# Bounding how many row-scatter DMAs are in flight in the GpSimd block of across_batch

A Trainium2 kernel in raw Bass, reviewed for correctness before it was run.

## The reference

~~~python
import numpy as np
import jax
import jax.numpy as jnp
def _softmax(x, axis=-1):
    return jax.nn.softmax(x, axis=axis)
def _gelu(x):
    return jax.nn.gelu(x, approximate=True)
def _silu(x):
    return jax.nn.silu(x)
def _sigmoid(x):
    return jax.nn.sigmoid(x)
def _layernorm(x, axis=-1, eps=1e-05):
    m = jnp.mean(x, axis=axis, keepdims=True)
    v = jnp.var(x, axis=axis, keepdims=True)
    return (x - m) / jnp.sqrt(v + eps)
def _scatter_add(tgt, idx, src, axis=0):
    return tgt.at[idx].add(src)
def _segment_sum(src, seg, n):
    return jax.ops.segment_sum(src, seg, n)
kernel_name = 'mk_recurrent_d2_jaxref_r8_880052'
def setup_inputs(seed: int=0):
    np.random.seed(seed)
    _w = jnp.asarray
    def _L0_attn_setup():
        import math
        import jax, jax.numpy as jnp
        import numpy as np
        H = 32
        NOPE = 64
        ROPE = 64
        VD = 128
        QHD = NOPE + ROPE
        KVR = 32
        EPS = 1e-06
        def _yarn_cos_sin(seq_len, dim=ROPE, base=10000.0, factor=128.0, beta_fast=32.0, beta_slow=1.0, orig_max=1024, mscale=1.0, mscale_all_dim=1.0):
            def corr_dim(r):
                return dim * math.log(orig_max / (r * 2 * math.pi)) / (2 * math.log(base))
            low = max(math.floor(corr_dim(beta_fast)), 0)
            high = min(math.ceil(corr_dim(beta_slow)), dim - 1)
            hi = high + 0.001 if low == high else float(high)
            ramp = np.clip((np.arange(dim // 2, dtype=np.float32) - low) / (hi - low), 0.0, 1.0)
            inv_freq_mask = 1.0 - ramp
            freq_extra = 1.0 / base ** (np.arange(0, dim, 2, dtype=np.float32) / dim)
            freq_inter = freq_extra / factor
            inv_freq = freq_inter * (1.0 - inv_freq_mask) + freq_extra * inv_freq_mask
            t = np.arange(seq_len, dtype=np.float32)
            freqs = np.outer(t, inv_freq)
            emb = np.concatenate([freqs, freqs], axis=-1)
            def gm(s, m):
                return 1.0 if s <= 1 else 0.1 * m * math.log(s) + 1.0
            ms = gm(factor, mscale) / gm(factor, mscale_all_dim)
            return (jnp.asarray(np.cos(emb) * ms), jnp.asarray(np.sin(emb) * ms))
        def _rmsnorm(x, w, eps=EPS):
            var = jnp.mean(jnp.square(x), axis=-1, keepdims=True)
            return x * jax.lax.rsqrt(var + eps) * w
        def _deinterleave(x):
            d = x.shape[-1]
            x = x.reshape(*x.shape[:-1], d // 2, 2)
            return jnp.concatenate([x[..., 0], x[..., 1]], axis=-1)
        def _rotate_half(x):
            d = x.shape[-1] // 2
            return jnp.concatenate([-x[..., d:], x[..., :d]], axis=-1)
        def _apply_rope(x, cos, sin):
            return x * cos + _rotate_half(x) * sin
        key = jax.random.key(seed)
        ks = jax.random.split(key, 6)
        B, S, D = (1, 256, 512)
        std = 0.02
        return {'x': jax.random.normal(ks[0], (B, S, D), dtype=jnp.float32), 'wq_a': jax.random.normal(ks[1], (128, D), dtype=jnp.float32) * std, 'q_a_ln_w': jnp.ones((128,), dtype=jnp.float32), 'wq_b': jax.random.normal(ks[2], (H * QHD, 128), dtype=jnp.float32) * std, 'wkv_a': jax.random.normal(ks[3], (KVR + ROPE, D), dtype=jnp.float32) * std, 'kv_a_ln_w': jnp.ones((KVR,), dtype=jnp.float32), 'wkv_b': jax.random.normal(ks[4], (H * (NOPE + VD), KVR), dtype=jnp.float32) * std, 'wo': jax.random.normal(ks[5], (D, H * VD), dtype=jnp.float32) * std}
    _L0_attn_in = _L0_attn_setup()
    def _L0_ffn_setup():
        import jax, jax.numpy as jnp
        import numpy as np
        IMAGE_START_POS = 34
        Q_START = IMAGE_START_POS + 72 + 1
        Q_END = -1
        LORA_ALPHA = 32
        LORA_RANK = 16
        SCALING = LORA_ALPHA / LORA_RANK
        key = jax.random.key(seed)
        ks = jax.random.split(key, 7)
        B_, S, D, O, E, R = (4, 256, 512, 512, 8, LORA_RANK)
        s = 0.02
        return {'x': jax.random.normal(ks[0], (B_, S, D), jnp.float32), 'W': jax.random.normal(ks[1], (O, D), jnp.float32) * s, 'b': jax.random.normal(ks[2], (O,), jnp.float32) * s, 'A': jax.random.normal(ks[3], (E, R, D), jnp.float32) * s, 'B': jax.random.normal(ks[4], (E, O, R), jnp.float32) * s, 'router_W': jax.random.normal(ks[5], (E, D), jnp.float32) * s, 'router_b': jax.random.normal(ks[6], (E,), jnp.float32) * s}
    _L0_ffn_in = _L0_ffn_setup()
    def _L1_attn_setup():
        import jax, jax.numpy as jnp
        import numpy as np
        B, C, L = (64, 64, 512)
        key = jax.random.key(seed)
        x = jax.random.normal(key, (B, C, L), dtype=jnp.float32)
        return {'x': x}
    _L1_attn_in = _L1_attn_setup()
    def _L1_ffn_setup():
        import jax, jax.numpy as jnp
        import numpy as np
        H, F, E, K = (512, 800, 8, 2)
        B, S = (1, 64)
        key = jax.random.key(seed)
        k0, k1, k2, k3, k4 = jax.random.split(key, 5)
        x = jax.random.normal(k0, (B, S, H), dtype=jnp.float32)
        gate_w = jax.random.normal(k1, (E, H), dtype=jnp.float32) * 0.02
        w1 = jax.random.normal(k2, (E, F, H), dtype=jnp.float32) * 0.02
        w3 = jax.random.normal(k3, (E, F, H), dtype=jnp.float32) * 0.02
        w2 = jax.random.normal(k4, (E, H, F), dtype=jnp.float32) * 0.02
        return {'x': x, 'gate_w': gate_w, 'w1': w1, 'w2': w2, 'w3': w3}
    _L1_ffn_in = _L1_ffn_setup()
    _d = {'L0_attn_x': _L0_attn_in['x'], 'L0_attn_wq_a': _L0_attn_in['wq_a'], 'L0_attn_q_a_ln_w': _L0_attn_in['q_a_ln_w'], 'L0_attn_wq_b': _L0_attn_in['wq_b'], 'L0_attn_wkv_a': _L0_attn_in['wkv_a'], 'L0_attn_kv_a_ln_w': _L0_attn_in['kv_a_ln_w'], 'L0_attn_wkv_b': _L0_attn_in['wkv_b'], 'L0_attn_wo': _L0_attn_in['wo'], 'L0_ffn_W': _L0_ffn_in['W'], 'L0_ffn_b': _L0_ffn_in['b'], 'L0_ffn_A': _L0_ffn_in['A'], 'L0_ffn_B': _L0_ffn_in['B'], 'L0_ffn_router_W': _L0_ffn_in['router_W'], 'L0_ffn_router_b': _L0_ffn_in['router_b'], 'L1_ffn_gate_w': _L1_ffn_in['gate_w'], 'L1_ffn_w1': _L1_ffn_in['w1'], 'L1_ffn_w2': _L1_ffn_in['w2'], 'L1_ffn_w3': _L1_ffn_in['w3']}
    _x0 = _d['L0_attn_x']
    _d['L0_attn_x'] = jax.random.normal(jax.random.fold_in(jax.random.key(seed), 1), (8, 256, 512), dtype=_x0.dtype)
    del _x0
    return _d
def reference(L0_attn_x, L0_attn_wq_a, L0_attn_q_a_ln_w, L0_attn_wq_b, L0_attn_wkv_a, L0_attn_kv_a_ln_w, L0_attn_wkv_b, L0_attn_wo, L0_ffn_W, L0_ffn_b, L0_ffn_A, L0_ffn_B, L0_ffn_router_W, L0_ffn_router_b, L1_ffn_gate_w, L1_ffn_w1, L1_ffn_w2, L1_ffn_w3):
    def _L0_attn_ref(x, wq_a, q_a_ln_w, wq_b, wkv_a, kv_a_ln_w, wkv_b, wo):
        import math
        import jax, jax.numpy as jnp
        import numpy as np
        H = 32
        NOPE = 64
        ROPE = 64
        VD = 128
        QHD = NOPE + ROPE
        KVR = 32
        EPS = 1e-06
        def _yarn_cos_sin(seq_len, dim=ROPE, base=10000.0, factor=128.0, beta_fast=32.0, beta_slow=1.0, orig_max=1024, mscale=1.0, mscale_all_dim=1.0):
            def corr_dim(r):
                return dim * math.log(orig_max / (r * 2 * math.pi)) / (2 * math.log(base))
            low = max(math.floor(corr_dim(beta_fast)), 0)
            high = min(math.ceil(corr_dim(beta_slow)), dim - 1)
            hi = high + 0.001 if low == high else float(high)
            ramp = np.clip((np.arange(dim // 2, dtype=np.float32) - low) / (hi - low), 0.0, 1.0)
            inv_freq_mask = 1.0 - ramp
            freq_extra = 1.0 / base ** (np.arange(0, dim, 2, dtype=np.float32) / dim)
            freq_inter = freq_extra / factor
            inv_freq = freq_inter * (1.0 - inv_freq_mask) + freq_extra * inv_freq_mask
            t = np.arange(seq_len, dtype=np.float32)
            freqs = np.outer(t, inv_freq)
            emb = np.concatenate([freqs, freqs], axis=-1)
            def gm(s, m):
                return 1.0 if s <= 1 else 0.1 * m * math.log(s) + 1.0
            ms = gm(factor, mscale) / gm(factor, mscale_all_dim)
            return (jnp.asarray(np.cos(emb) * ms), jnp.asarray(np.sin(emb) * ms))
        def _rmsnorm(x, w, eps=EPS):
            var = jnp.mean(jnp.square(x), axis=-1, keepdims=True)
            return x * jax.lax.rsqrt(var + eps) * w
        def _deinterleave(x):
            d = x.shape[-1]
            x = x.reshape(*x.shape[:-1], d // 2, 2)
            return jnp.concatenate([x[..., 0], x[..., 1]], axis=-1)
        def _rotate_half(x):
            d = x.shape[-1] // 2
            return jnp.concatenate([-x[..., d:], x[..., :d]], axis=-1)
        def _apply_rope(x, cos, sin):
            return x * cos + _rotate_half(x) * sin
        B, S, D = x.shape
        m = 0.1 * 1.0 * math.log(128.0) + 1.0
        softmax_scale = QHD ** (-0.5) * m * m
        q = _rmsnorm(x @ wq_a.T, q_a_ln_w) @ wq_b.T
        q = q.reshape(B, S, H, QHD)
        q_nope, q_pe = (q[..., :NOPE], q[..., NOPE:])
        ckv_kpe = x @ wkv_a.T
        ckv, k_pe = (ckv_kpe[..., :KVR], ckv_kpe[..., KVR:])
        kv = _rmsnorm(ckv, kv_a_ln_w) @ wkv_b.T
        kv = kv.reshape(B, S, H, NOPE + VD)
        k_nope, v = (kv[..., :NOPE], kv[..., NOPE:])
        cos, sin = _yarn_cos_sin(S)
        q_pe = _apply_rope(_deinterleave(q_pe), cos[None, :, None, :], sin[None, :, None, :])
        k_pe = _apply_rope(_deinterleave(k_pe), cos[None, :, :], sin[None, :, :])
        q_full = jnp.concatenate([q_nope, q_pe], axis=-1)
        k_full = jnp.concatenate([k_nope, jnp.broadcast_to(k_pe[:, :, None, :], (B, S, H, ROPE))], axis=-1)
        scores = jnp.einsum('bqhd,bkhd->bhqk', q_full, k_full) * softmax_scale
        causal = jnp.tril(jnp.ones((S, S), dtype=bool))
        scores = jnp.where(causal[None, None], scores, jnp.finfo(scores.dtype).min)
        attn = jax.nn.softmax(scores, axis=-1)
        out = jnp.einsum('bhqk,bkhd->bqhd', attn, v).reshape(B, S, H * VD)
        return out @ wo.T
    def _L0_ffn_ref(x, W, b, A, B, router_W, router_b):
        import jax, jax.numpy as jnp
        import numpy as np
        IMAGE_START_POS = 34
        Q_START = IMAGE_START_POS + 72 + 1
        Q_END = -1
        LORA_ALPHA = 32
        LORA_RANK = 16
        SCALING = LORA_ALPHA / LORA_RANK
        x_q = x[:, Q_START:Q_END, :]
        q = x_q.mean(axis=1)
        logits = q @ router_W.T + router_b
        routing = jax.nn.softmax(logits, axis=-1)
        base = x @ W.T + b
        t = jnp.einsum('bsd,erd->bser', x, A)
        lora = jnp.einsum('bser,eor,be->bso', t, B, routing) * SCALING
        return base + lora
    def _L1_attn_ref(x):
        import jax, jax.numpy as jnp
        import numpy as np
        B, C, L = (64, 64, 512)
        b, c, l = x.shape
        q = jnp.transpose(x, (2, 0, 1))
        scale = jnp.asarray(c, x.dtype) ** 0.5
        scores = jnp.einsum('lnc,lmc->lnm', q, q) / scale
        prob = jax.nn.softmax(scores, axis=-1)
        msg = jnp.einsum('lnm,lmc->lnc', prob, q)
        return x + jnp.transpose(msg, (1, 2, 0))
    def _L1_ffn_ref(x, gate_w, w1, w2, w3):
        import jax, jax.numpy as jnp
        import numpy as np
        H, F, E, K = (512, 800, 8, 2)
        B, S = (1, 64)
        b, s, h = x.shape
        xt = x.reshape(-1, h)
        T = xt.shape[0]
        logits = xt @ gate_w.T
        probs = jax.nn.softmax(logits, axis=-1)
        top_vals, top_idx = jax.lax.top_k(probs, K)
        top_vals = top_vals / jnp.sum(top_vals, axis=-1, keepdims=True)
        w_full = jnp.zeros((T, E), dtype=xt.dtype).at[jnp.arange(T)[:, None], top_idx].add(top_vals)
        h1 = jnp.einsum('th,efh->tef', xt, w1)
        h3 = jnp.einsum('th,efh->tef', xt, w3)
        act = jax.nn.silu(h1) * h3
        expert_out = jnp.einsum('tef,ehf->teh', act, w2)
        y = jnp.einsum('te,teh->th', w_full, expert_out)
        return y.reshape(b, s, h)
    x = L0_attn_x
    xn = _layernorm(x, axis=-1)
    s = _L0_attn_ref(xn, L0_attn_wq_a, L0_attn_q_a_ln_w, L0_attn_wq_b, L0_attn_wkv_a, L0_attn_kv_a_ln_w, L0_attn_wkv_b, L0_attn_wo)
    g = _silu(_L0_ffn_ref(xn, L0_ffn_W, L0_ffn_b, L0_ffn_A, L0_ffn_B, L0_ffn_router_W, L0_ffn_router_b))
    x = x + s * g
    xn = _layernorm(x, axis=-1)
    s = _L1_attn_ref(xn)
    g = _silu(_L1_ffn_ref(xn, L1_ffn_gate_w, L1_ffn_w1, L1_ffn_w2, L1_ffn_w3))
    x = x + s * g
    return x
_drawn_inputs = setup_inputs
def setup_inputs(seed=0):
    import zlib
    import numpy as np
    out = dict(_drawn_inputs(seed))
    spreads = {'L0_attn_q_a_ln_w': (1.0, 0.6), 'L0_attn_kv_a_ln_w': (1.0, 0.6)}
    factors = {'L0_attn_wq_a': 8.0,
     'L0_attn_wq_b': 8.0,
     'L0_attn_wkv_a': 6.703,
     'L0_attn_wkv_b': 6.364,
     'L0_attn_wo': 7.035,
     'L0_ffn_W': 7.728,
     'L0_ffn_b': 8.0,
     'L0_ffn_A': 8.0,
     'L0_ffn_B': 8.0,
     'L0_ffn_router_W': 8.0,
     'L0_ffn_router_b': 8.0,
     'L1_ffn_gate_w': 8.0,
     'L1_ffn_w1': 8.0,
     'L1_ffn_w2': 8.0,
     'L1_ffn_w3': 8.0}
    for name, (base, spread) in spreads.items():
        noise = np.random.default_rng([zlib.crc32(name.encode()), seed]).standard_normal(out[name].shape)
        drawn = base * np.exp(spread * noise) if base else spread * noise
        out[name] = jnp.asarray(drawn.astype(out[name].dtype))
    for name, factor in factors.items():
        out[name] = (out[name] * factor).astype(out[name].dtype)
    return out
~~~

## The kernel before

This version passed the check below.

Parts that the change does not touch are left out, as marked.

~~~python
import math
from contextlib import ExitStack
import numpy as np
import concourse.bass as bass
from concourse import mybir
F32 = mybir.dt.float32
F32R = mybir.dt.float32r
BF16 = mybir.dt.bfloat16
I32 = mybir.dt.int32
ALU = mybir.AluOpType
ACT = mybir.ActivationFunctionType
AX = mybir.AxisListType
ds = bass.ds
P = 128
NB, SEQ, D = 8, 256, 512
NT = NB * SEQ // P
KT_PER_D = D // P
H, NOPE, ROPE, VD, KVR, QR = 32, 64, 64, 128, 32, 128
KC = ROPE + KVR
QKW = QR + KC
NE, RANK = 8, 16
E, FF = 8, 800
FT = FF // P
FR = FF - FT * P
MSCALE = 0.1 * math.log(128.0) + 1.0
SCALE = (NOPE + ROPE) ** -0.5 * MSCALE * MSCALE
LORA_SCALE = 2.0
MEAN_FROM, MEAN_TO = 107, 255
LN_EPS, RMS_EPS = 1e-5, 1e-6
BIG = -1.0e30
HIGH, LOW = 0, 1
PASSES = ((HIGH, HIGH), (HIGH, LOW), (LOW, HIGH))
NBLK = 2 * NB * SEQ // P + E - 1
PT_RING = 8
EARLY_ROWS = NT - 2
XN_BUFS, GATE_BUFS = 4, 3
CONSTS = {}
# ... lines 38 to 44 left out
NCONST = _at
LAYER1_AT, LAYER2_AT = CONSTS["causal"][0], CONSTS["same_l"][0]
W13 = KT_PER_D * 2 * FF
SLOT = W13 + (FT + 1) * D
CHUNK = 2 * FF
CHUNKS = ([(k * 2 * FF, P, 2 * FF) for k in range(KT_PER_D)] +
          [(W13 + t * D, P, FT // 2 * D) for t in (0, FT // 2)] + [(W13 + FT * D, 3 * FR, D)])
REST_LOW = slice(0, FR)
REST_ALOW = slice(2 * FR, 3 * FR)
def shape_constants():
# ... lines 55 to 75 left out
    put("earlier_e", np.tile((e[None, :] < e[:, None]).reshape(1, -1), (P, 1)))
    put("tile_starts", np.tile([-1] + [P * k for k in range(1, 16)], (P, 1)))
    put("block_ids", np.tile(np.arange(NBLK), (P, 1)))
    put("by_parity", np.tile(np.concatenate([np.arange(0, NBLK + 1, 2), np.arange(1, NBLK + 1, 2)]), (P, 1)))
    put("fold4", p[:, None] % 32 == e[None, :])
    put("prefer", np.tile(E - e, (P, 1)))
# ... lines 82 to 93 left out
def build(nc, a, out):
    with ExitStack() as ctx:
        s = Stages(nc, ctx, a, out)
        def sb(scope, name, shape, dt=F32):
            return scope.enter_context(nc.sbuf_tensor(name, shape, dt))
# ... lines 99 to 111 left out
        s.bank = [ctx.enter_context(nc.psum_tensor(f"bank{i}", [P, 1024], F32)) for i in range(4)]
        s.zeros_ready, s.blank = s.sem("zeros_ready"), s.sem("blank")
        s.x1 = nc.dram_tensor("x_after_layer1", [NB * SEQ, D], F32, kind="Internal").ap()
        s.gates = nc.dram_tensor("gates", [NB * SEQ, D], F32, kind="Internal").ap()
        s.gates_stored = [s.sem(f"gates_stored{i}") for i in range(GATE_BUFS)]
        s.messages = nc.dram_tensor("layer2_attention", [NB * SEQ, D], F32, kind="Internal").ap()
        s.xs = nc.dram_tensor("rows_by_expert", [NBLK * P, D], F32, kind="Internal").ap()
        s.ys = nc.dram_tensor("results_by_row", [NBLK * P, D], F32, kind="Internal").ap()
# ... lines 120 to 154 left out
class Stages:
# ... lines 156 to 166 left out
    def sem(self, name):
        taken = self.semaphores.enter_context(self.nc.semaphore(name))
# ... lines 169 to 182 left out
def first_stage(s):
# ... lines 184 to 187 left out
    XN = s.carve(XN_BUFS, D)
    wqkv = s.carve(KT_PER_D, QKW)
    A = s.carve(KT_PER_D, P)
# ... lines 191 to 202 left out
    QKA = s.carve(NT, QKW)
    wo = s.carve(2, 2, D)
    W = s.carve(KT_PER_D, D)
    B = s.carve(D)
    G = s.carve(GATE_BUFS, D)
# ... lines 208 to 221 left out
    GROUPS = ((0, 1), (1, 2)) + tuple((t, t + 2) for t in range(2, NT, 2))
    LASTG = len(GROUPS) - 1
    FOLD_AFTER = (8, 11)
# ... lines 225 to 232 left out
    MEANS, LOGITS, MAXED, EXPS, SPREAD, RT_PS = range(1, 7)
# ... lines 234 to 547 left out
def attention(s):
    nc, sem, psum, const, ident = s.nc, s.sem, s.psum, s.const, s.ident
    X = s.X
    s.at = s.keep
    QT = s.carve(2, H, P)
    Pr = s.carve(4, 4, SEQ)
    PT = s.PT
    OT = s.OT
# ... lines 556 to 576 left out
    LAST = NB - 1
    PRO = 8
# ... lines 579 to 831 left out
            hf = three[1] // 4 % 2
            sc.activation(OT[:, HIGH, 4 * P * hf:4 * P * hf + 4 * P], psum(7), ACT.Copy).then_inc(o_out, 1)
        if m in (5, 13) and not (first and m == 5) or (not live and m == 3):
            tile = b * 2 - 1 if m in (5, 3) else b * 2
            act.wait_ge(x_summed, tile + 1)
            nc.scalar.activation(X[:, ds(tile, 1)].rearrange("p t n -> p (t n)"), x_new, ACT.Copy).then_inc(x_done, 1)
    def q_leaves(act, m, n):
        act.wait_ge(q_turned, n + PRO)
        qt, u = ((m - 1) // 8 + 1) % 2, (m - 1) % 8
        nc.scalar.activation(QT[0:KC, qt, 4 * u:4 * u + 4], psum(4)[0:KC].rearrange("p (h q) -> p h q", h=4),
                             ACT.Copy).then_inc(q_out, 1)
    def pool_step(pool, b, m, first=False, live=True):
        g = nc.gpsimd
        n = b * 16 + m
        one = parts(b, m, first)(1)
        if one and (live or m < 1):
            pool.wait_ge(summed, n)
            w = kw(one[1])
            pr = Pr[:, one[1] % 4, :, 0:w]
            g.tensor_tensor(pr, pr, rs[:, one[1] % 2].unsqueeze(2).broadcast_to([P, 4, w]), ALU.mult).then_inc(normed, 1)
        if chunk_here(b, m, live):
            q_sum(pool, m, n)
        if last_entry(b) and b == LAST and m == 6:
            pool.wait_ge(seed_ready, 1)
            pool.wait_ge(early_var, 1)
            g.tensor_tensor(early_rs, s.mv[:, 0:EARLY_ROWS, 1], early_root, ALU.pow).then_inc(early_seed, 1)
    def q_sum(pool, m, n):
        pool.wait_ge(roped, n + PRO + 1)
        q = qtok[:, m % 2, :, 0:ROPE]
        nc.gpsimd.tensor_tensor(q, q, qrot[:, m % 2], ALU.add).then_inc(q_added, 1)
    def whole(eng, step):
        for m in range(16):
            step(eng, 0, m, first=True)
        with eng.Fori(1, LAST) as b:
            for m in range(16):
                step(eng, b, m)
        for m in range(16):
            step(eng, LAST, m)
        for m in range(4):
            step(eng, NB, m, live=False)
    with nc.Block() as block:
        @block.tensor
        def _(pe):
            w = PE(pe)
            for m in range(-8, 0):
                w.chunk(0, m, m)
                if m > -8:
                    w.turn_q(0, m, m)
            whole(pe, pe_step)
        @block.vector
        def _(dve):
            for t in range(2):
                dve.wait_ge(q_staged, t + 1)
                nc.vector.tensor_tensor(qs[:, LOW, t], s.QAT[:, t], qs[:, HIGH, t], ALU.subtract).then_inc(q_low, 1)
            for m in range(-8, 0):
                rope(dve, 0, m, m)
            whole(dve, dve_step)
        @block.scalar
        def _(act):
            for t in range(2):
                nc.scalar.activation(qs[:, HIGH, t], s.QAT[:, t], ACT.Copy).then_inc(q_staged, 1)
            for m in range(-7, 0):
                q_leaves(act, m, m)
            for i, stored in enumerate(s.gates_stored):
                act.wait_ge(stored, 16 * len(range(i, NT, GATE_BUFS)))
            whole(act, act_step)
        @block.gpsimd
        def _(pool):
            nc.gpsimd.memset(zeros, 0.0).then_inc(s.zeros_ready, 1)
            for of_first_stage in s.done_with:
                pool.sem_clear(of_first_stage)
            nc.gpsimd.memset(early_root, -0.5).then_inc(seed_ready, 1)
            for m in range(-8, 0):
                q_sum(pool, m, m)
            whole(pool, pool_step)
        @block.sync
        def _(sp):
            def load(t, par):
                sp.dma_start(gate[:, par], s.gates[ds(t * P, P), :]).then_inc(gate_in[par], 16)
            def keep(t):
                sp.wait_ge(x_done, t + 1)
                sp.dma_start(s.x1[ds(t * P, P), :], X[:, ds(t, 1)].rearrange("p t n -> p (t n)")).then_inc(
                    s.x1_stored, 16)
            for i, stored in enumerate(s.gates_stored):
                sp.wait_ge(stored, 16 * len(range(i, NT, GATE_BUFS)))
            load(0, 0)
            load(1, 1)
            sp.wait_ge(s.zeros_ready, 1)
            sp.dma_start(s.xs.rearrange("(n p) h -> p n h", p=P),
                         zeros.unsqueeze(1).broadcast_to([P, NBLK, D])).then_inc(s.blank, 16)
            sp.dma_start(s.ys.rearrange("(n p) h -> p n h", p=P),
                         zeros.unsqueeze(1).broadcast_to([P, NBLK, D])).then_inc(s.blank, 16)
            with sp.Fori(0, NT // 2 - 1) as i:
                for par in range(2):
                    keep(i * 2 + par)
                    load(i * 2 + par + 2, par)
            keep(NT - 2)
            keep(NT - 1)
def bring_chunk(eng, s, e, c, to):
    at, rows, n = CHUNKS[c]
    if at < W13:
        return eng.dma_start(to[:, 0:n], s.a["w13"][e][:, at:at + n])
    t = (at - W13) // D
    if rows < P:
        return eng.dma_start(to[0:rows, 0:n], s.a["w2_rest"][e])
    return eng.dma_start(to[:, 0:n].rearrange("p (t n) -> p t n", n=D),
                         s.a["w2"][e, t * P:(t + n // D) * P].rearrange("(t p) n -> p t n", p=P))
def parts_of(s, c, at0):
    at, rows, n = CHUNKS[c]
    return s.W[0:rows, at0 + at:at0 + at + n], s.W[0:rows, at0 + SLOT + at:at0 + SLOT + at + n]
def low_of(s, c, raw, at0):
    high, low = parts_of(s, c, at0)
    if c == len(CHUNKS) - 1:
        raw, high = raw[REST_LOW], high[REST_LOW]
        low = high
    return s.nc.gpsimd.tensor_tensor(low, raw, high, ALU.subtract)
def across_batch(s):
    nc, sem, psum, const, ident = s.nc, s.sem, s.psum, s.const, s.ident
    X, xs, raw = s.X, s.xs, s.raw0
    ROUNDS = 8
    INV = 1.0 / math.sqrt(SEQ)
    XP = s.carve(2, D // 16, P)
    result = s.carve(2, NT, P)
    LT = result.rearrange("p r t c -> p (r t c)")
    s.C, s.C_from = s.carve(NCONST - LAYER2_AT), LAYER2_AT
    mv, rs, root = s.mv[:, EARLY_ROWS:], s.carve(NT - EARLY_ROWS), s.carve(NT - EARLY_ROWS)
    xn_ready = s.xn_ready
    g1 = s.carve(KT_PER_D, 32)
    onesb, beforeb, zerosb = s.carve(P // 2, dt=BF16), s.carve(P // 2, dt=BF16), s.carve(E * (NT + 1) // 2, dt=BF16)
    starts, of_block, odd = s.carve(E), s.carve(NBLK), s.carve(NBLK)
    slotf, swap, keep, crossed = (s.carve(2, NT) for _ in range(4))
    until, below, n_below = s.carve(2), s.carve(2, NBLK + 1), s.carve(2, 2)
    n_blocks = s.carve(E)
    which = s.carve(NBLK, E - 1)
    mx, nb, sm, rc = s.carve(2, 4), s.carve(2, 4), s.carve(2, 4), s.carve(2, 4)
    shared_at = s.at
    XT = s.carve(2, KT_PER_D, 4 * P)
    p, key = s.carve(NT, E), s.carve(NT, E)
    top, sums = s.carve(NT), s.carve(NT)
    first, second, rest = s.carve(NT, E), s.carve(NT, E), s.carve(NT, E)
    chosen = s.carve(NT * E // 2, dt=BF16).rearrange("p (t e) -> p t e", e=E)
    within, small1, small2 = s.carve(NT, E), s.carve(NT, E), s.carve(NT, E)
    over = s.carve(E, 16)
    before_e, row_starts = s.carve(E, E), s.carve(E)
    vals = s.carve(NT, 2)
    s.at = shared_at
    xg, pt, pr = s.carve(3, 2, 4, P), s.carve(2, 4, P), s.carve(3, 4, P)
    by_rows = XP.rearrange("p k g (b l) -> p k b g l", l=16)
    POOL_XP = NT // 2
    NCH = len(CHUNKS)
    ACT_HIGH, POOL_LOW, DVE_LOW = {0: 2, 1: 3, 3: 4, 4: 5, 6: 6}, (0, 1), {1: 2, 2: 3, 4: 4}
    (dv, turned, turned_out, g1_in, zeroed, logit, logit_out, lt, p_ex, p_exd,
     chosen_ready, counted, slots_ready, sorted_, mask_ready, consts2_in) = (sem(n) for n in (
         "l2_dve", "x1_turned", "x1_turned_out", "g1_in", "zeroed",
         "logit", "logit_out", "logit_turned", "p_ex", "p_exd", "chosen_ready", "counted", "slots_ready", "sorted",
         "mask_ready", "consts2_in"))
    (a_scored, a_maxed, a_bias, a_exp, a_recip, a_norm, a_pt, a_pt_out, a_xt, a_xt_a, a_xt_v, a_msg, a_added) = (
        sem(n) for n in ("a_scored", "a_maxed", "a_bias", "a_exp", "a_recip", "a_norm", "a_pt", "a_pt_out", "a_xt",
                         "a_xt_a", "a_xt_v", "a_msg", "a_added"))
    var_ready, rooted = sem("l2_var"), sem("l2_rooted")
    first_high, pool_low, dve_low, batched_p, batched_v = (sem(n) for n in (
        "first_high", "pool_low", "dve_low", "batched_p", "batched_v"))
    def raw_of(c):
        at, rows, n = CHUNKS[c]
        return raw[0:rows, c % 2, 0:n]
    with nc.Block() as block:
        @block.sync
        def _(sp):
            sp.wait_ge(zeroed, 2)
            sp.dma_start(g1[:, :, 0:E], s.a["gate1"]).then_inc(g1_in, 16)
            sp.dma_start(s.C, s.a["consts"][:, LAYER2_AT:]).then_inc(consts2_in, 16)
            for c in range(NCH):
                if c in (2, 3):
                    sp.wait_ge(pool_low, c - 1)
                if c >= 4:
                    sp.wait_ge(dve_low, c - 3)
                bring_chunk(sp, s, 0, c, raw[:, c % 2]).then_inc(s.raw0_in[c % 2], 16)
            for two in range(ROUNDS // 2):
                sp.wait_ge(a_added, 4 * (two + 1))
                sp.dma_start(s.messages[:, P * two:P * two + P].rearrange("(t p) h -> p t h", p=P),
                             result[:, two % 2]).then_inc(s.messages_stored[two], 16)
        @block.gpsimd
        def _(pool):
            nc.gpsimd.memset(root, -0.5).then_inc(zeroed, 1)
            nc.gpsimd.memset(g1, 0.0).then_inc(zeroed, 1)
            pool.wait_ge(zeroed, 1)
            pool.wait_ge(var_ready, 1)
            nc.gpsimd.tensor_tensor(rs, mv[:, :, 1], root, ALU.pow).then_inc(rooted, 1)
            nc.gpsimd.memset(onesb, 1.0).then_inc(zeroed, 1)
            nc.gpsimd.memset(zerosb, 0.0).then_inc(zeroed, 1)
            for t in range(POOL_XP):
                pool.wait_ge(xn_ready, t + 1)
                nc.gpsimd.tensor_copy(by_rows[:, t % 2, t // 2], X[:, t].rearrange("p (g l) -> p g l", l=16)).then_inc(
                    batched_p, 1)
            for c in POOL_LOW:
                pool.wait_ge(first_high, c + 1)
                low_of(s, c, raw_of(c), 0).then_inc(pool_low, 1)
            pool.wait_ge(s.blank, 32)
            pool.wait_ge(slots_ready, 2)
            for t in range(NT):
                for k in range(2):
                    nc.gpsimd.indirect_dma_start(
                        out=xs, out_offset=bass.IndirectOffsetOnAxis(ap=s.slots[:, t, k:k + 1], axis=0),
                        in_=X[:, t], in_offset=None).then_inc(sorted_, 16)
            pool.wait_ge(sorted_, 16 * 2 * NT)
        @block.scalar
        def _(act):
            sc = nc.scalar
            def logits_leave(c):
                act.wait_ge(logit, c + 1)
                sc.activation(LT[:, 512 * c:512 * c + 512], psum(2 + c % 2), ACT.Copy).then_inc(logit_out, 1)
            for t in range(NT):
                act.wait_ge(turned, t + 1)
                if t % 4 == 0 and t >= 8:
                    act.wait_ge(logit, t // 4 - 1)
                at = P * (t % 4)
                ps = psum(t % 2).rearrange("p (k n) -> p k n", k=4)
                sc.activation(XT[:, t // 4 % 2, :, at:at + P], ps, ACT.Copy).then_inc(turned_out, 1)
                if t % 4 == 2 and t > 4:
                    logits_leave(t // 4 - 1)
            logits_leave(3)
            def high_of(c):
                act.wait_ge(s.raw0_in[c % 2], 16 * (c // 2 + 1))
                sc.activation(parts_of(s, c, 0)[HIGH], raw_of(c), ACT.Copy).then_inc(first_high, 1)
            high_of(0)
            act.wait_ge(p_ex, 1)
            sc.activation(p, p, ACT.Exp).then_inc(p_exd, 1)
            high_of(1)
            def bring_x(r):
                act.wait_ge(a_xt, 2 * r + 1)
                if r >= 3:
                    act.wait_ge(a_msg, 2 * (r - 2))
                sc.activation(xg[:, r % 3, 0], psum(4).rearrange("p (g c) -> p g c", g=4), ACT.Copy).then_inc(a_xt_a, 1)
            def bring_p(r):
                act.wait_ge(a_pt, r + 1)
                sc.activation(pt[:, r % 2], psum(6).rearrange("p (g c) -> p g c", g=4), ACT.Copy).then_inc(a_pt_out, 1)
            for r in range(ROUNDS + 2):
                if r >= 2:
                    bring_p(r - 2)
                if r < ROUNDS:
                    act.wait_ge(a_bias, r + 1)
                    for g in range(4):
                        last = sc.activation(pr[:, r % 3, g], psum(2 + r % 2)[:, P * g:P * g + P], ACT.Exp,
                                             bias=nb[:, r % 2, g:g + 1], scale=INV, accum_out=sm[:, r % 2, g:g + 1])
                    last.then_inc(a_exp, 1)
                    bring_x(r)
                if r in ACT_HIGH:
                    high_of(ACT_HIGH[r])
        @block.vector
        def _(dve):
            v = nc.vector
            step = Chain(dve, dv)
            by_entry = result.rearrange("p r (b k) (g l) -> p r k g b l", k=2, l=16)
            v.tensor_scalar(mv[:, :, 1], mv[:, :, 1], LN_EPS, None, ALU.add).then_inc(var_ready, 1)
            dve.wait_ge(rooted, 1)
            root_refined(v, step, rs, root, mv[:, :, 1])
            dve.wait_ge(s.x1_stored, 16 * NT)
            for t in range(EARLY_ROWS, NT):
                i = t - EARLY_ROWS
                v.tensor_scalar(X[:, t], X[:, t], mv[:, i, 0:1], rs[:, i:i + 1], ALU.subtract,
                                ALU.mult).then_inc(xn_ready, 1)
            for t in range(POOL_XP, NT):
                dve.wait_ge(xn_ready, t + 1)
                v.tensor_copy(by_rows[:, t % 2, t // 2], X[:, t].rearrange("p (g l) -> p g l", l=16)).then_inc(batched_v, 1)
            dve.wait_ge(consts2_in, 16)
            v.tensor_copy(s.maskb[:, :], const("same_l")).then_inc(mask_ready, 1)
            v.tensor_copy(beforeb, const("before")).then_inc(mask_ready, 1)
            dve.wait_ge(lt, 1)
            step.then(v.tensor_copy(p, psum(7)[:, 0:P].rearrange("p (t e) -> p t e", t=NT)))
            step.then(v.tensor_reduce(top, p, AX.X, ALU.max))
            v.tensor_tensor(p, p, top.unsqueeze(2).broadcast_to([P, NT, E]), ALU.subtract).then_inc(p_ex, 1)
            dve.wait_ge(p_exd, 1)
            step.then(v.tensor_reduce(sums, p, AX.X, ALU.add))
            step.then(v.reciprocal(sums, sums))
            step.then(v.tensor_tensor(p, p, sums.unsqueeze(2).broadcast_to([P, NT, E]), ALU.mult))
            def largest(of, value, to):
                step.then(v.tensor_reduce(value, of, AX.X, ALU.max))
                step.then(v.tensor_tensor(key, of, value.unsqueeze(2).broadcast_to([P, NT, E]), ALU.is_equal))
                step.then(v.tensor_tensor(key, key, const("prefer").unsqueeze(1).broadcast_to([P, NT, E]), ALU.mult))
                step.then(v.tensor_reduce(top, key, AX.X, ALU.max))
                step.then(v.tensor_tensor(to, key, top.unsqueeze(2).broadcast_to([P, NT, E]), ALU.is_equal))
            largest(p, vals[:, :, 0], first)
            step.then(v.scalar_tensor_tensor(out=rest, in0=first, scalar=-2.0, in1=p, op0=ALU.mult, op1=ALU.add))
            largest(rest, vals[:, :, 1], second)
            v.tensor_tensor(chosen, first, second, ALU.add).then_inc(chosen_ready, 1)
            step.then(v.tensor_tensor(sums, vals[:, :, 0], vals[:, :, 1], ALU.add))
            step.then(v.reciprocal(sums, sums))
            step.then(v.tensor_tensor(s.gatew, vals, sums.unsqueeze(2).broadcast_to([P, NT, 2]), ALU.mult))
            dve.wait_ge(counted, 1)
            counts = psum(7)[:, 128:128 + E * (NT + 1)].rearrange("p (t e) -> p t e", e=E)
            step.then(v.tensor_tensor(over, counts[:, NT].unsqueeze(2).broadcast_to([P, E, 16]),
                                      const("tile_starts").unsqueeze(1).broadcast_to([P, E, 16]), ALU.is_gt))
            step.then(v.tensor_reduce(n_blocks, over, AX.X, ALU.add))
            step.then(v.tensor_tensor(before_e, n_blocks.unsqueeze(1).broadcast_to([P, E, E]),
                                      const("earlier_e", "p (e f) -> p e f", e=E), ALU.mult))
            step.then(v.tensor_reduce(starts, before_e, AX.X, ALU.add))
            step.then(v.tensor_scalar(row_starts, starts, float(P), None, ALU.mult))
            step.then(v.tensor_tensor(within, counts[:, 0:NT], row_starts.unsqueeze(1).broadcast_to([P, NT, E]), ALU.add))
            step(v.tensor_tensor(small1, first, within, ALU.mult))
            step.then(v.tensor_tensor(small2, second, within, ALU.mult))
            step(v.tensor_reduce(slotf[:, 0], small1, AX.X, ALU.add))
            step.then(v.tensor_reduce(slotf[:, 1], small2, AX.X, ALU.add))
            v.tensor_tensor(s.slots[:, :, 0], slotf[:, 0], slotf[:, 1], ALU.min).then_inc(slots_ready, 1)
            v.tensor_tensor(s.slots[:, :, 1], slotf[:, 0], slotf[:, 1], ALU.max).then_inc(slots_ready, 1)
            for r in range(ROUNDS + 3):
                if r >= 3:
                    of = r - 3
                    if of % 2 == 0 and of >= 4:
                        dve.wait_ge(s.messages_stored[of // 2 - 2], 16)
                    for k in range(2):
                        dve.wait_ge(a_msg, 2 * of + k + 1)
                        v.tensor_tensor(by_entry[:, of // 2 % 2, k, 4 * (of % 2):4 * (of % 2) + 4],
                                        psum(k).rearrange("p (g b l) -> p g b l", g=4, b=NB),
                                        XP[:, k, 4 * of:4 * of + 4].rearrange("p g (b l) -> p g b l", b=NB),
                                        ALU.add).then_inc(a_added, 1)
                if r < ROUNDS:
                    dve.wait_ge(a_scored, r + 1)
                    v.tensor_reduce(mx[:, r % 2], psum(2 + r % 2).rearrange("p (g k) -> p g k", g=4), AX.X,
                                    ALU.max).then_inc(a_maxed, 1)
                    dve.wait_ge(a_maxed, r + 1)
                    v.tensor_scalar(nb[:, r % 2], mx[:, r % 2], -INV, None, ALU.mult).then_inc(a_bias, 1)
                    dve.wait_ge(a_xt, 2 * r + 2)
                    if r >= 3:
                        dve.wait_ge(a_msg, 2 * (r - 2))
                    v.tensor_copy(xg[:, r % 3, 1], psum(5).rearrange("p (g c) -> p g c", g=4)).then_inc(a_xt_v, 1)
                    dve.wait_ge(a_exp, r + 1)
                    v.reciprocal(rc[:, r % 2], sm[:, r % 2]).then_inc(a_recip, 1)
                    dve.wait_ge(a_recip, r + 1)
                    v.tensor_tensor(pr[:, r % 3], pr[:, r % 3], rc[:, r % 2].unsqueeze(2).broadcast_to([P, 4, P]),
                                    ALU.mult).then_inc(a_norm, 1)
                if r in DVE_LOW:
                    c = DVE_LOW[r]
                    high, low = parts_of(s, c, 0)
                    dve.wait_ge(first_high, c + 1)
                    v.tensor_tensor(low, raw_of(c), high, ALU.subtract).then_inc(dve_low, 1)
            ranked = s.gatew.rearrange("p t k -> p k t")
            step(v.tensor_tensor(swap[:, 0], slotf[:, 0], slotf[:, 1], ALU.is_gt))
            step(v.tensor_tensor(swap[:, 1], slotf[:, 0], slotf[:, 1], ALU.is_gt))
            step(v.tensor_tensor(keep[:, 0], slotf[:, 0], slotf[:, 1], ALU.is_lt))
            step.then(v.tensor_tensor(keep[:, 1], slotf[:, 0], slotf[:, 1], ALU.is_lt))
            step(v.tensor_tensor(crossed[:, 0], ranked[:, 1], swap[:, 0], ALU.mult))
            step(v.tensor_tensor(crossed[:, 1], ranked[:, 0], swap[:, 1], ALU.mult))
            step.then(v.tensor_tensor(keep, ranked, keep, ALU.mult))
            step(v.tensor_tensor(ranked, keep, crossed, ALU.add))
            step(v.tensor_copy(until[:, 0:1], starts[:, E - 1:E]))
            step.then(v.tensor_tensor(until[:, 1:2], starts[:, E - 1:E], n_blocks[:, E - 1:E], ALU.add))
            step.then(v.tensor_tensor(below, until.unsqueeze(2).broadcast_to([P, 2, NBLK + 1]),
                                      const("by_parity").unsqueeze(1).broadcast_to([P, 2, NBLK + 1]), ALU.is_gt))
            step.then(v.tensor_reduce(n_below, below.rearrange("p i (r n) -> p i r n", r=2), AX.X, ALU.add))
            step(v.tensor_scalar(s.landed, n_below, 16.0, 16.0, ALU.mult, ALU.add))
            step(v.scalar_tensor_tensor(out=s.ends, in0=starts, scalar=1.0, in1=n_blocks, op0=ALU.add, op1=ALU.add))
            step.then(v.tensor_tensor(which, const("block_ids").unsqueeze(2).broadcast_to([P, NBLK, E - 1]),
                                      starts[:, 1:E].unsqueeze(1).broadcast_to([P, NBLK, E - 1]), ALU.is_ge))
            step.then(v.tensor_reduce(of_block, which, AX.X, ALU.add))
            step(v.tensor_scalar(s.ready_at, of_block, float(len(CHUNKS)), 1.0, ALU.mult, ALU.add))
            step.then(v.tensor_scalar(odd, of_block, 1.0, None, ALU.is_equal))
            for k in (3.0, 5.0, 7.0):
                step.then(v.scalar_tensor_tensor(out=odd, in0=of_block, scalar=k, in1=odd, op0=ALU.is_equal,
                                                 op1=ALU.add))
            step(v.tensor_scalar(s.slot_at, odd, 2.0 * SLOT, None, ALU.mult))
        @block.tensor
        def _(pe):
            mm, tr = nc.tensor.matmul, nc.tensor.transpose
            def route(c):
                if c == 0:
                    pe.wait_ge(g1_in, 16)
                pe.wait_ge(turned_out, 4 * c + 4)
                if c >= 2:
                    pe.wait_ge(logit_out, c - 1)
                for k in range(4):
                    last = mm(psum(2 + c % 2)[32 * k:32 * k + 32], g1[:, k], XT[:, c % 2, k], start=True, stop=True)
                last.then_inc(logit, 1)
            for t in range(NT):
                pe.wait_ge(xn_ready, t + 1)
                if t >= 2:
                    pe.wait_ge(turned_out, t - 1)
                for k in range(4):
                    last = tr(psum(t % 2)[:, P * k:P * k + P], X[:, t, P * k:P * k + P], ident)
                last.then_inc(turned, 1)
                if t % 4 == 1 and t > 4:
                    route(t // 4 - 1)
            route(3)
            pe.wait_ge(consts2_in, 16)
            for t in range(NT):
                pe.wait_ge(logit_out, t // 4 + 1)
                last = mm(psum(7)[:, E * t:E * t + E], LT[:, P * t:P * t + P], const("fold4"), start=True, stop=True)
            last.then_inc(lt, 1)
            def count():
                pe.wait_ge(chosen_ready, 1)
                pe.wait_ge(zeroed, 4)
                counts = psum(7)[:, 128:128 + E * (NT + 1)]
                mm(counts, onesb, zerosb, start=True, stop=False, skip_group_check=True)
                mm(counts[:, 0:E * NT], beforeb, chosen.rearrange("p t e -> p (t e)"), start=False, stop=False,
                   skip_group_check=True)
                for t in range(NT):
                    last = mm(counts[:, E * (t + 1):].rearrange("p (t e) -> p t e", e=E), onesb,
                              chosen[:, t:t + 1].broadcast_to([P, NT - t, E]), start=False, stop=(t == NT - 1),
                              skip_group_check=True)
                last.then_inc(counted, 1)
            def score(r):
                if r >= 2:
# ... lines 1233 to 1280 left out
def experts(s):
# ... lines 1282 to 1287 left out
    HF = FF // 2
# ... lines 1289 to 1297 left out
    S = place[:, 0:NT * D].rearrange("p (t n) -> p t n", n=D)
# ... lines 1299 to 1311 left out
    SCALED_FIRST, BESIDE_LAST = 6, 6
    high_in = [sem(f"high_in{i}") for i in range(2)]
    NCH = len(CHUNKS)
# ... lines 1315 to 1587 left out
ROPE_ORDER = np.concatenate([np.arange(0, ROPE, 2), np.arange(1, ROPE, 2)])
def lay_out(i):
# ... lines 1590 to 1596 left out
    r = {
# ... lines 1598 to 1614 left out
        "w2_rest": np.tile(f("L1_ffn_w2").transpose(0, 2, 1)[:, FT * P:], (1, 3, 1)),
    }
    return {k: np.ascontiguousarray(v) for k, v in r.items()}
def kernel(**inputs):
# ... lines 1619 to 1622 left out
    aps = {k: nc.dram_tensor(k, v.shape, mybir.dt.from_np(v.dtype), kind="ExternalInput").ap()
           for k, v in arrays.items()}
    out = nc.dram_tensor("out", (NB * SEQ, D), F32, kind="ExternalOutput").ap()
# ... lines 1626 to 1629 left out
~~~

## The change

The GpSimd program sorts the normalised rows into expert order with 32 indirect DMAs, two per tile, all counted on `sorted_`. The change paces this stream: from tile 4 on, at every second tile, GpSimd waits until all but four of the scatters issued so far have been counted. At most eight scatters are then outstanding, which limits pressure on the descriptor ring and on the DMA engines shared with the weight loads and message stores. The addresses, the data and the closing wait for all 32 scatters stay as they were.

~~~diff
--- before.py
+++ after.py
@@ -1028,8 +1028,10 @@
                 low_of(s, c, raw_of(c), 0).then_inc(pool_low, 1)
             pool.wait_ge(s.blank, 32)
             pool.wait_ge(slots_ready, 2)
             for t in range(NT):
+                if t > 2 and t % 2 == 0:
+                    pool.wait_ge(sorted_, 16 * (2 * t - 4))
                 for k in range(2):
                     nc.gpsimd.indirect_dma_start(
                         out=xs, out_offset=bass.IndirectOffsetOnAxis(ap=s.slots[:, t, k:k + 1], axis=0),
                         in_=X[:, t], in_offset=None).then_inc(sorted_, 16)
~~~

## The check

The check is the build for the chip, then a run in the instruction-level simulator with its race detector on. The run must end, and the outputs must be finite and agree with the reference within bounds. The ways it can end:

A. it passes
B. a data race: two accesses to the same memory (SBUF, PSUM or DRAM) that nothing orders, a PSUM bank conflict among them
C. a semaphore race: a wait that different increments can meet, or an increment or clear that is not ordered with a wait and can change what the wait sees
D. deadlock or hang: instructions wait on each other for ever, whether the build finds the cycle, the simulator stops, or the run times out
E. NaN or inf turns up in an output or on the way
F. wrong values: finite, but they differ from the reference by more than the check allows
G. a read of memory that was never written or still holds another tile's data, or an access out of bounds
H. the build refuses the kernel: no space, an operand or instruction that the hardware rules do not allow, or a check of the builder such as low-precision accumulation
I. the chip stops the program with an error

## The review, before the run

The only new instruction is `pool.wait_ge(sorted_, 16 * (2 * t - 4))`, under `if t > 2 and t % 2 == 0`. With NT = 16 it runs at t = 4, 6, 8, 10, 12 and 14.

**Counts.** Before tile t, 2t scatters have been issued, and each ends in `.then_inc(sorted_, 16)`.
- t = 4: 8 issued, up to 128 possible, wait for 64.
- t = 6: 12 issued, up to 192, wait for 128.
- t = 8, 10, 12: waits for 192, 256 and 320 against 256, 320 and 384 possible.
- t = 14: 28 issued, up to 448, wait for 384.
- End: `pool.wait_ge(sorted_, 16 * 2 * NT)` is 512, the sum of all 32.

Every threshold lies at or below what has already been issued. The waits depend on no other engine, so no cycle arises and no wait is unreachable. In the code shown, nothing else increments `sorted_`.

**Which increments meet a wait.** This place deserves the least trust. Before the change, `sorted_` was waited on only at its full total, so the completion order of the 32 scatters did not matter. Now the semaphore is read at partial totals while several DMAs are in flight on it.

At t = 4, eight scatters may all be outstanding and 64 is four scatters' worth. Scatters 0 to 3 can supply it, and so can 4 to 7 or any mixture of partial completions. No earlier wait on this semaphore separates them.

At t = 6, eight may again be outstanding: four left uncounted plus the four issued for tiles 4 and 5. The value 128 again names no particular set. The same holds through t = 14.

Issue from one engine does not settle this. The Trainium skill's page "DMA: Bandwidth & Descriptors" says that a DMA's 16 increments come from engines finishing independently, that a shared semaphore can therefore be filled by a later transfer, and that each in-flight slot should have its own.

Much of the rest of the kernel follows that discipline. It uses `s.messages_stored[two]` per store, `gates_stored{i}` per buffer, `gate_in[par]` per parity, and `s.raw0_in[c % 2]` with reload gated by `pool_low` or `dve_low`. `x1_stored` and `blank` are waited on only at their totals in the code shown. The new wait departs from this, and a detector that asks which increments satisfy a wait has an ambiguous answer at t = 4.

**Does any data depend on the partial wait?** No. Nothing is overwritten or read on its strength. `X[:, t]` and `s.slots` are only read by the scatters, and the final 512 wait is still there. Even a wrongly satisfied wait would give right numbers, so a failure would be the detector's objection to the semaphore and not bad output. If the detector treats the GpSimd DMA queue as completing in order, the version passes.

**Checked and found safe.**
- Zeroing of `xs` before the scatters is still ordered by `pool.wait_ge(s.blank, 32)`, the total of its two DMAs.
- Slot indices are ready by `pool.wait_ge(slots_ready, 2)`. The two increments come from VectorE and the wait is for both.
- The X tiles are final: `pool.wait_ge(xn_ready, t + 1)` covers the GpSimd copies, and VectorE waits on `xn_ready` for every later tile before it writes the slots.
- `low_of` for `POOL_LOW` comes before the loop, so the SP weight loads waiting on `pool_low` are not delayed by the throttle.
- The scratch reused at `shared_at` contains neither `X` nor `s.slots`.
- No PSUM bank, shape, dtype or numeric operation changes. The wait takes a plain integer, so the build has nothing new to refuse.

Chances: A 0.20, B 0.03, C 0.73, D 0.02, E 0.00, F 0.01, G 0.00, H 0.01, I 0.00.

Forecast: C.

## The result

The version failed with a semaphore race.

~~~text
SemaphoreRace: Pool (I-4846) waits for semaphore $205 sorted >= 64, which can be met by Pool (I-4822) (incremented it to 16), Pool (I-4825) (incremented it to 32), Pool (I-4828) (incremented it to 48), Pool (I-4831) (incremented it to 64) and also by Pool (I-4834) (incremented it to 80), Pool (I-4837) (incremented it to 96), Pool (I-4840) (incremented it to 112), Pool (I-4843) (incremented it to 128): on hardware the wait may pass after either.
~~~

## The repair

A later version passed the same check. Against the failing version:

~~~diff
--- before.py
+++ after.py
@@ -975,26 +975,27 @@
     before_e, row_starts = s.carve(E, E), s.carve(E)
     vals = s.carve(NT, 2)
     s.at = shared_at
     xg, pt, pr = s.carve(3, 2, 4, P), s.carve(2, 4, P), s.carve(3, 4, P)
     by_rows = XP.rearrange("p k g (b l) -> p k b g l", l=16)
     POOL_XP = NT // 2
     NCH = len(CHUNKS)
     ACT_HIGH, POOL_LOW, DVE_LOW = {0: 2, 1: 3, 3: 4, 4: 5, 6: 6}, (0, 1), {1: 2, 2: 3, 4: 4}
     (dv, turned, turned_out, g1_in, zeroed, logit, logit_out, lt, p_ex, p_exd,
-     chosen_ready, counted, slots_ready, sorted_, mask_ready, consts2_in) = (sem(n) for n in (
+     chosen_ready, counted, slots_ready, mask_ready, consts2_in) = (sem(n) for n in (
          "l2_dve", "x1_turned", "x1_turned_out", "g1_in", "zeroed",
-         "logit", "logit_out", "logit_turned", "p_ex", "p_exd", "chosen_ready", "counted", "slots_ready", "sorted",
+         "logit", "logit_out", "logit_turned", "p_ex", "p_exd", "chosen_ready", "counted", "slots_ready",
          "mask_ready", "consts2_in"))
     (a_scored, a_maxed, a_bias, a_exp, a_recip, a_norm, a_pt, a_pt_out, a_xt, a_xt_a, a_xt_v, a_msg, a_added) = (
         sem(n) for n in ("a_scored", "a_maxed", "a_bias", "a_exp", "a_recip", "a_norm", "a_pt", "a_pt_out", "a_xt",
                          "a_xt_a", "a_xt_v", "a_msg", "a_added"))
     var_ready, rooted = sem("l2_var"), sem("l2_rooted")
+    sorted_ = [sem(f"sorted{i}") for i in range(2)]
     first_high, pool_low, dve_low, batched_p, batched_v = (sem(n) for n in (
         "first_high", "pool_low", "dve_low", "batched_p", "batched_v"))
     def raw_of(c):
         at, rows, n = CHUNKS[c]
         return raw[0:rows, c % 2, 0:n]
     with nc.Block() as block:
         @block.sync
         def _(sp):
             sp.wait_ge(zeroed, 2)
@@ -1023,25 +1024,27 @@
                 pool.wait_ge(xn_ready, t + 1)
                 nc.gpsimd.tensor_copy(by_rows[:, t % 2, t // 2], X[:, t].rearrange("p (g l) -> p g l", l=16)).then_inc(
                     batched_p, 1)
             for c in POOL_LOW:
                 pool.wait_ge(first_high, c + 1)
                 low_of(s, c, raw_of(c), 0).then_inc(pool_low, 1)
             pool.wait_ge(s.blank, 32)
             pool.wait_ge(slots_ready, 2)
             for t in range(NT):
-                if t > 2 and t % 2 == 0:
-                    pool.wait_ge(sorted_, 16 * (2 * t - 4))
+                four = t // 2
+                if four >= 2 and t % 2 == 0:
+                    pool.wait_ge(sorted_[four % 2], 16 * 4 * (four // 2))
                 for k in range(2):
                     nc.gpsimd.indirect_dma_start(
                         out=xs, out_offset=bass.IndirectOffsetOnAxis(ap=s.slots[:, t, k:k + 1], axis=0),
-                        in_=X[:, t], in_offset=None).then_inc(sorted_, 16)
-            pool.wait_ge(sorted_, 16 * 2 * NT)
+                        in_=X[:, t], in_offset=None).then_inc(sorted_[four % 2], 16)
+            for landed in sorted_:
+                pool.wait_ge(landed, 16 * NT)
         @block.scalar
         def _(act):
             sc = nc.scalar
             def logits_leave(c):
                 act.wait_ge(logit, c + 1)
                 sc.activation(LT[:, 512 * c:512 * c + 512], psum(2 + c % 2), ACT.Copy).then_inc(logit_out, 1)
             for t in range(NT):
                 act.wait_ge(turned, t + 1)
                 if t % 4 == 0 and t >= 8:
~~~

## Which parts matter

Each of these was run through the same check:

- the repair without its part at lines 984 to 986 (from `chosen_ready, counted, slots_ready, sorted_, mask_ready, consts2_in) =`) of the failing version: passed the check

## Why

The fault is the new wait together with the increments it reads. All 32 scatters end in `.then_inc(sorted_, 16)` on one semaphore, and `pool.wait_ge(sorted_, 16 * (2 * t - 4))` asks for a partial total of it.

The message fits the first execution of the wait. The threshold 64 occurs only at t = 4, where 16 * (2 * 4 - 4) = 64. By then tiles 0 to 3 have issued 2 * 4 = 8 scatters, and the tool lists exactly eight incrementers, from I-4822 to I-4843.

In the tool's count the first four take the semaphore to 16, 32, 48 and 64, and the next four to 80, 96, 112 and 128. No earlier wait on `sorted_` separates the two sets, so any increments adding up to 64 satisfy the wait. The code means "all but four of the scatters issued so far have landed", but the value 64 does not say which four, nor, on a chip, that any of them has landed whole. Issue order from GpSimd does not help, since a DMA increments at completion.

The version before had only `pool.wait_ge(sorted_, 16 * 2 * NT)`, which is 512 and the sum of all 32 increments. No smaller set of them can meet it, so completion order did not matter, and that version passed. By the same arithmetic the waits at t = 6 to 14 are also partial: 128 out of a possible 192, up to 384 out of 448. The single message does not show what the checker says of them.

The repair makes two semaphores, `sorted_ = [sem(f"sorted{i}") for i in range(2)]`, and gives alternate groups of four scatters to each through `four = t // 2` and `.then_inc(sorted_[four % 2], 16)`. The wait becomes `pool.wait_ge(sorted_[four % 2], 16 * 4 * (four // 2))`:

- t = 4 (`four` = 2): semaphore 0, threshold 64. Only group 0 has been issued on it, worth 64.
- t = 6 (`four` = 3): semaphore 1, threshold 64. Only group 1 has been issued on it.
- t = 8 and 10: 128 on each, from two groups.
- t = 12 and 14: 192 on each, from three groups.
- End: `pool.wait_ge(landed, 16 * NT)` is 256 on each, from four groups of four scatters.

Every wait now asks for everything issued so far on its semaphore, so it names one set of DMAs. This is a cure: the group two back must really have landed while the group just before may still fly, which gives the bound of eight. The list, the group index, the increment, the paced wait and the final loop work together. No run takes them apart.

Removing `sorted_` and `"sorted"` from the big tuple of semaphores has nothing to do with the fault. The repair without that part passed. The later list assignment rebinds the name, and the old semaphore is merely unused.

A single semaphore with a wait for the full `16 * 2 * t` should also be unambiguous, but it would drain all scatters at each pause. Not run.

## On a chip

The ambiguity is real on hardware: the Trainium skill's page "DMA: Bandwidth & Descriptors" says that a later transfer's early engine completions can fill a shared semaphore's count, so the wait may pass with all eight scatters still incomplete and the intended limit of eight would not hold. By the code shown, wrong values would not follow, because the scatters only read `X` and `s.slots`, nothing is reused on the strength of the partial wait, and the closing wait for 512 remains. Nothing was run on a chip.

## The review in hindsight

The review was right. The deciding step was to compare each threshold with the amount already issued ("t = 4: 8 issued, up to 128 possible, wait for 64") and then to ask which scatters could supply the 64. It also separated a semaphore objection from wrong output, by showing that no buffer depends on the partial wait.

One count is too low. "At t = 6, eight may again be outstanding: four left uncounted plus the four issued for tiles 4 and 5" treats 64 as four whole DMAs. The review's own remark about "any mixture of partial completions" contradicts that. On the chip, eight half-finished scatters also make 64, so twelve could be outstanding at t = 6. The verdict does not depend on this.

## What to carry to other kernels

When a change adds a wait for part of a DMA semaphore's total, compare the threshold with everything already issued on that semaphore. If more has been issued than is asked for, and nothing such as an earlier wait separates the increments, the value names no particular transfers, even when one engine issued them all.
To pace a stream of DMAs, rotate groups over as many semaphores as groups may be in flight, and wait on each for its full issued total before the next group is issued on it. A final wait for the grand total can be sound while a partial wait on the same semaphore is not.
